# A change to a kernel

A Trainium2 kernel in raw Bass. Each change is traced through the code before it is run; then its result is given, and at the end why.

## The inputs

From the reference program:

~~~python
kernel_name = 'mk_cond_seq_d2_seqx_r4_1e7ce3'
~~~

The reference program's inputs, by name, type and shape:

~~~text
x: float32 [8, 256, 256]
cond_1024: float32 [8, 256]
mask_BxSxSx11_ik0: int32 [8, 256, 256, 11]
L0_cond_W_self: float32 [256, 512]
L0_cond_b_self: float32 [256]
L0_cond_w_bias: float32 [11]
L0_cond_b_bias: float32 []
L0_cond_Wq: float32 [2, 256, 256]
L0_cond_bq: float32 [2, 256]
L0_cond_Wk: float32 [2, 256, 256]
L0_cond_bk: float32 [2, 256]
L0_cond_Wout: float32 [2, 16, 16, 256]
L0_cond_bout: float32 [2, 256]
L1_cond_Wm: float32 [256, 1536]
L1_cond_bm: float32 [1536]
L1_cond_Lam_re: float32 [64]
L1_cond_Lam_im: float32 [64]
L1_cond_B_re: float32 [64, 256]
L1_cond_B_im: float32 [64, 256]
L1_cond_C_re: float32 [256, 64]
L1_cond_C_im: float32 [256, 64]
L1_cond_D_diag: float32 [256]
L1_cond_log_step: float32 [64]
L1_cond_Wc: float32 [256, 512]
L1_cond_bc: float32 [512]
L1_cond_W1: float32 [256, 1024]
L1_cond_b1: float32 [1024]
L1_cond_W2: float32 [1024, 256]
L1_cond_b2: float32 [256]
~~~

## The kernel

This version passes the check below. Parts that the changes do not touch are left out, as marked.

~~~python
from contextlib import ExitStack
import numpy as np
import concourse.bass as bass
from concourse import mybir
F32 = mybir.dt.float32
F32R = mybir.dt.float32r
I32 = mybir.dt.int32
ALU = mybir.AluOpType
ACT = mybir.ActivationFunctionType
AX_X = mybir.AxisListType.X
P = 128
B = 8
N = 256
F = 256
KT = F // P
NT = N // P
# ... lines 17 to 19 left out
M = 20
L = 11
HM = H * M
HB = P // G
CH = 6
CR = CH * M
# ... lines 26 to 28 left out
KV = B * M
GB = 4
GR = GB * M
S = 64
FF = 4 * F
FT = FF // P
# ... lines 35 to 50 left out
C_SIGN = C_TIME + N
# ... lines 52 to 90 left out
def build(nc, dram):
    ctx = ExitStack()
    with ctx:
        def sb(name, shape, dt=F32):
            return ctx.enter_context(nc.sbuf_tensor(name, shape, dt))
        def sem(name):
            return ctx.enter_context(nc.semaphore(name))
        def f32(ap):
            return ap.bitcast(F32)
# ... lines 100 to 103 left out
        gsel_r = sb("gsel_r", [P, GB, CR], F32R)
# ... lines 105 to 109 left out
        w1 = stage[:, 0:2].rearrange("p a (b n) -> p (a b) n", n=FF)
        w2 = stage[:, 2:4].rearrange("p a (b n) -> p (a b) n", n=F)
        wself_h, wself_l = sb("wself_h", [P, KT, F], F32R), sb("wself_l", [P, KT, F], F32R)
        wq_h, wq_l = sb("wq_h", [P, KT, D * F], F32R), sb("wq_l", [P, KT, D * F], F32R)
        gl_h, gl_l = sb("gl_h", [P, FT, N], F32R), sb("gl_l", [P, FT, N], F32R)
        wk_h, wk_l, wout_h, wout_l = (g[:, k * FT // 2:(k + 1) * FT // 2].rearrange("p (k a) n -> p k (a n)", k=KT)
                                      for g in (gl_h, gl_l) for k in range(2))
        w1_h, w1_l = sb("w1_h", [P, KT, FF], F32R), sb("w1_l", [P, KT, FF], F32R)
        w2_h, w2_l = sb("w2_h", [P, FT, F], F32R), sb("w2_l", [P, FT, F], F32R)
        NMOD = 8 * KT
        late = sb("late", [P, KT * NMOD * P])
        wmod = late[:, :].rearrange("p (k n) -> p k n", k=KT)
# ... lines 122 to 124 left out
        condT = sb("condT", [P, KT, P])
        rows = sb("rows", [1, F + D * F])
        small = sb("small", [P, 2 * D * KT + NMOD + FT + 2 * KT])
        bq, bk, bmod, b12 = (small[:, a:b] for a, b in (
            (0, D * KT), (D * KT, 2 * D * KT), (2 * D * KT, 2 * D * KT + NMOD),
            (2 * D * KT + NMOD, 2 * D * KT + NMOD + FT + 2 * KT)))
        lbias = sb("lbias", [P, L + 1])
        wbias, bbias = lbias[:, 0:L], lbias[:, L:L + 1]
        xkv = sb("xkv", [P, KT, KV])
        xkv_h, xkv_l = sb("xkv_h", [P, KT, KV], F32R), sb("xkv_l", [P, KT, KV], F32R)
        nzkv = sb("nzkv", [P, KV], F32R)
# ... lines 136 to 142 stand in the diff
        sc = sb("sc", [P, 40])
        sci = sb("sci", [P, 1], I32)
        bri = sb("bri", [P, 2, F])
        bw = sb("bw", [P, 2, F])
        bt = sb("bt", [P, 3, F])
        bwT = sb("bwT", [P, KT, 2, P])
        cri = sb("cri", [P, 2, F])
        cw = sb("cw", [P, 2, F])
# ... lines 151 to 155 left out
        xT = sb("xT", [P, KT, N])
        x = sb("x", [P, NT, F])
        adj = sb("adj", [P, NT * D * M, L], I32)
        x_h, x_l = sb("x_h", [P, KT, N], F32R), sb("x_l", [P, KT, N], F32R)
# ... lines 160 to 197 left out
        sign = const[:, C_SIGN:C_SIGN + 1]
        fh, fl = v(6), v(7)
        kr, ki, kis, krs = v(23), v(24), v(26), v(27)
        tb = [v[:, k] for v in (res, y2_kept, uT) for k in range(2)]
        ps = ctx.enter_context(nc.psum_tensor("ps", [P, 8, 512], F32))
        ROWS, FEAT, SCORE, PROB, B6, B7 = 0, 1, 2, 4, 6, 7
        VO = PROB, B7
        def bank(n, *dims):
            size = int(np.prod(dims))
            return ps[:, n, 0:size] if len(dims) == 1 else ps[:, n, 0:size].rearrange(
                "p (a b) -> p a b", a=dims[0])
        s_const, s_wselfq, s_rows, s_small, s_lam, s_bri, s_cri, s_wmod = (sem(n) for n in (
            "const_loaded", "wselfq_loaded", "rows_loaded", "small_loaded", "lam_loaded", "b_loaded",
            "c_loaded", "wmod_loaded"))
# ... lines 212 to 214 left out
        high = sem("high_parts")
        low, low_mlp = sem("low_parts"), sem("low_parts_mlp")
        at = {n: k + 1 for k, n in enumerate(split_order)}
        parts = {"wself": (wself, wself_h, wself_l), "xkv": (xkv, xkv_h, xkv_l), "wk": (wk, wk_h, wk_l),
                 "wq": (wq, wq_h, wq_l), "wout": (wout, wout_h, wout_l), "w1": (w1, w1_h, w1_l),
                 "w2": (w2, w2_h, w2_l)}
        cleared, consts_r, cond_ready, qw_ready, kv_sums, nzkv_ready = (sem(n) for n in (
# ... lines 222 to 224 left out
        vo_ready, vo_hs, vo_ls, vo_spread, vo_copied = (sem(n) for n in (
            "vo_ready", "vo_h_ready", "vo_l_ready", "vo_spread", "vo_copied"))
        mod_ready, mod_copied, params_step = sem("mod_ready"), sem("mod_copied"), sem("params_ready")
        s5_step, turns, rot_ready, bw_ready, cw_ready, bwt_ready, bwt_copied = (sem(n) for n in (
            "s5_step", "turns_ready", "rot_ready", "bw_ready", "cw_ready", "bwt_ready", "bwt_copied"))
        tables_step, weights_step = sem("tables_step"), sem("weights_step")
        turn_parts, b_scales = sem("turn_parts_ready"), sem("b_scales_ready")
        s_xT, s_x, s_adj, s_out = (sem(n) for n in ("xT_loaded", "x_loaded", "adj_loaded", "out_stored"))
        x_high, x_low = sem("x_high"), sem("x_low")
# ... lines 234 to 242 left out
        pt_ready, pt_copied, attended, y_ready = (sem(n) for n in (
# ... lines 244 to 258 left out
        def waited(eng, signal, value):
            if not (isinstance(value, int) and value <= 0):
                eng.wait_ge(signal, value)
        def stepper(eng, chain):
            count = {}
            def step(ins, signal=chain):
                count[signal.name] = count.get(signal.name, 0) + 1
                ins.then_inc(signal, 1)
# ... lines 267 to 273 stand in the diff
            turn(None, None, B - 1, B - 2)
            turn(None, None, None, B - 1)
        @block.sync
        def _(sp):
            def load_xT(u):
                waited(sp, x_low, u)
                sp.dma_start(xT[:], dram["xT"][bass.ds(u, 1)].rearrange("b p k n -> (b p) k n")).then_inc(s_xT, 16)
            def load_adj(u):
                waited(sp, counted, u)
                waited(sp, label_floats, u)
                sp.dma_start(adj[:], dram["adj"][bass.ds(u, 1)].rearrange("b p t l -> (b p) t l")).then_inc(s_adj, 16)
            def load_x(u):
                waited(sp, y_ready, u)
# ... lines 287 to 297 left out
            for name in ("wk", "wq"):
                sp.dma_start(parts[name][0][:], dram[name]).then_inc(loaded[name], 16)
# ... lines 300 to 325 left out
        def _(pool):
# ... lines 327 to 341 left out
            def x_parts(u):
                pool.wait_ge(x_high, u + 1)
                pool.tensor_tensor(x_l[:], xT[:], f32(x_h[:]), ALU.subtract).then_inc(x_low, 1)
            def label_weights(u):
                pool.wait_ge(label_floats, u + 1)
                pool.tensor_tensor(weighed[:], weighed[:], wbias[:].unsqueeze(1).broadcast_to([P, NT * D * M, L]),
                                   ALU.mult).then_inc(label_weighed, 1)
            def key_blocks(u):
                waited(pool, scored, NT * u)
                keys = kh[:, :, bass.ds(u * M, M)]
                pool.tensor_tensor(kbd[:], keys.unsqueeze(2).broadcast_to([P, D * KT, HB, M]),
                                   const[:, C_KMASK:C_KMASK + HB].unsqueeze(1).unsqueeze(3)
# ... lines 354 to 359 stand in the diff
                                   ALU.mult).then_inc(vbd_ready, 1)
            def probabilities(u, t):
                pool.wait_ge(inverted, NT * u + t + 1)
                pool.tensor_tensor(soft[:, t], soft[:, t], srec[:, t].unsqueeze(2).broadcast_to([P, D * H, M]),
                                   ALU.mult).then_inc(probs_ready, 1)
            def rstd_of(u, k):
                pool.wait_ge(mv_s[k], NT * u + NT)
                pool.tensor_tensor(veps[:, k], mv[:, k, :, 1], eps[:], ALU.add).then_inc(veps_s[k], 1)
                pool.wait_ge(veps_s[k], u + 1)
                pool.tensor_tensor(rstd[:, k], veps[:, k], half[:], ALU.pow).then_inc(rstd_s[k], 1)
                pool.wait_ge(rstd_s[k], u + 1)
                pool.tensor_tensor(mrs[:, k], mv[:, k, :, 0], rstd[:, k], ALU.mult).then_inc(mrs_s[k], 1)
            def take_s5_params(u):
                waited(pool, a_ready, KT * u)
                pool.tensor_copy(cur_a[:], par_a[:, bass.ds(u, 1), :].rearrange("p b k -> p (b k)")).then_inc(cur_a_s, 1)
            def take_mlp_params(u):
                waited(pool, m_ready, KT * u)
                pool.tensor_copy(cur_f[:], par_f[:, bass.ds(u, 1), 0:4].rearrange("p b k -> p (b k)")).then_inc(cur_f_s, 1)
            def take_gate(u):
                pool.wait_ge(ff_copied, KT * (GIVEN + u))
                pool.tensor_copy(cur_g[:], par_f[:, bass.ds(u, 1), 4:8].rearrange("p b k -> p (b k)")).then_inc(cur_g_s, 1)
            def skip_term(u):
# ... lines 382 to 397 stand in the diff
                if ub is not None:
# ... lines 399 to 407 stand in the diff
                    rstd_of(ub, 1)
                if un is not None:
                    x_parts(un)
                if ua is not None:
                    rstd_of(ua, 0)
# ... lines 413 to 425 left out
            for part in (PI2_H, PI2_M, PI2_L):
                step(pool.tensor_scalar(w, n, part, None, ALU.mult))
                step(pool.tensor_tensor(th, th, w, ALU.subtract))
            step(pool.tensor_scalar(r, th, 1.0 / TWO_PI, None, ALU.mult))
            step(pool.tensor_scalar(fh, r, 4096.0, ROUND, ALU.mult, ALU.add))
            step(pool.tensor_scalar(fh, fh, ROUND, 1.0 / 4096, ALU.subtract, ALU.mult))
            step(pool.tensor_tensor(fl, r, fh, ALU.subtract), turn_parts)
            pool.wait_ge(kh_copied, D * KT)
            pool.wait_ge(s_const, 16)
# ... lines 435 to 445 stand in the diff
            step(pool.tensor_tensor(nr, a, cs, ALU.mult))
            step(pool.tensor_scalar(nr, nr, 1.0, None, ALU.subtract))
# ... lines 448 to 450 left out
            step(pool.tensor_tensor(den, den, e, ALU.add))
# ... lines 452 to 456 left out
            step(pool.tensor_tensor(ki, ki, e, ALU.subtract))
            step(pool.memset(c2, -1.0))
            step(pool.tensor_tensor(den, den, c2, ALU.pow))
            step(pool.tensor_tensor(kr, kr, den, ALU.mult))
            step(pool.tensor_tensor(ki, ki, den, ALU.mult))
# ... lines 462 to 472 stand in the diff
            def tokens_high(u):
                act.wait_ge(s_xT, 16 * u + 16)
                waited(act, feat_ready, u)
                act.activation(x_h[:], xT[:], ACT.Copy).then_inc(x_high, 1)
            def label_float(u):
                act.wait_ge(s_adj, 16 * u + 16)
                waited(act, label_sums, u)
                act.activation(weighed[:], adj[:], ACT.Copy).then_inc(label_floats, 1)
            def features_high(u):
                act.wait_ge(feat_ready, u + 1)
                act.activation(sf_h[:], bank(FEAT, KT, N), ACT.Copy).then_inc(feat_h, 1)
            def queries(u, d):
                act.wait_ge(q_ready, D * u + d + 1)
                for k in range(KT):
                    act.activation(qT[:, d, k], bank(ROWS + d, KT, N)[:, k], ACT.Identity,
                                   bias=bq[:, d * KT + k:d * KT + k + 1]).then_inc(q_copied, 1)
            def additive(u):
                act.wait_ge(addt_ready, u + 1)
                act.activation(addT[:], bank(PROB + 1, NT, P), ACT.Copy).then_inc(addt_copied, 1)
            def exponentials(u, t):
                act.wait_ge(shifted_s, NT * u + t + 1)
                act.activation(soft[:, t], soft[:, t], ACT.Exp).then_inc(exped, 1)
            def transposed(u, t):
                act.wait_ge(pt_ready, NT * u + t + 1)
                act.activation(pT[0:CR, t], ps[0:CR, PROB:PROB + D, 0:NC * P], ACT.Copy).then_inc(pt_copied, 1)
            def s5_input(u):
                act.wait_ge(lnt_ready[0], u + 1)
                act.wait_ge(cur_a_s, u + 1)
                for k in range(KT):
                    act.activation(uT[:, k], bank(B6, KT, N)[:, k], ACT.Identity, bias=cur_a[:, 2 + k:3 + k],
                                   scale=cur_a[:, k:k + 1]).then_inc(u_ready, 1)
            def mlp_input(u):
                act.wait_ge(lnt_ready[1], u + 1)
                act.wait_ge(cur_f_s, u + 1)
                waited(act, m_ls, u)
                for k in range(KT):
                    act.activation(mt[:, k], bank(B6, KT, N)[:, k], ACT.Identity, bias=cur_f[:, 2 + k:3 + k],
                                   scale=cur_f[:, k:k + 1]).then_inc(m_ready, 1)
            def gelus(u, q):
                if q == 0:
                    act.wait_ge(ff_ready, KT * (GIVEN + u))
                act.wait_ge(h_ready, FT // 2 * u + q + 1)
# ... lines 515 to 517 left out
                act.wait_ge(gelu_s, FT * u + 2 * q + 2)
                act.activation(gl_h[:, 2 * q:2 * q + 2], gl[:, 2 * q:2 * q + 2], ACT.Copy).then_inc(gl_hs, 1)
            def mlp_output(u):
                act.wait_ge(cur_g_s, u + 1)
                for k in range(KT):
# ... lines 523 to 551 stand in the diff
                    label_float(un)
                    tokens_high(un)
# ... lines 554 to 571 stand in the diff
            act.dma_start(small[:], dram["small"]).then_inc(s_small, 16)
            act.dma_start(lbias[:], dram["lbias"].broadcast_to([P, L + 1])).then_inc(s_small, 16)
            high_part("wself")
            high_part("xkv")
            tokens_high(0)
            high_part("wk")
            act.dma_start(bri[:], dram["b_ri"]).then_inc(s_bri, 16)
            act.dma_start(cri[:], dram["c_ri"]).then_inc(s_cri, 16)
            act.wait_ge(skv_ready, 1)
            act.activation(skv_h[:], bank(SCORE, KT, KV), ACT.Copy).then_inc(skv_hs, 1)
# ... lines 582 to 589 left out
            label_float(0)
            high_part("wout")
            queries(0, 0)
            queries(0, 1)
            act.wait_ge(turns, 2)
# ... lines 595 to 618 stand in the diff
            def three(out, wh, wl, xh, xl, first, last):
                pe.matmul(out, wh, xh, start=first, stop=False, skip_group_check=True)
                pe.matmul(out, wh, xl, start=False, stop=False, skip_group_check=True)
                return pe.matmul(out, wl, xh, start=False, stop=last, skip_group_check=True)
            def rowsums(u):
                pe.wait_ge(x_high, u + 1)
                pe.wait_ge(x_low, u + 1)
                waited(pe, q_copied, D * KT * u)
                for k in range(KT):
                    for part in (x_h, x_l):
                        last = pe.matmul(bank(ROWS, N), ones_r[:], part[:, k], start=k == 0 and part is x_h,
                                         stop=k == KT - 1 and part is x_l)
                last.then_inc(row_sums, 1)
            def features(u):
                waited(pe, y_ready, u)
# ... lines 634 to 639 left out
                for f in range(KT):
                    last = pe.matmul(bank(FEAT, KT, N)[:, f], qw[:, f * P:(f + 1) * P], nz[:], start=False,
                                     stop=f == KT - 1, skip_group_check=True)
                last.then_inc(feat_ready, 1)
            def queries(u, d):
# ... lines 645 to 647 left out
                for f in range(KT):
                    cols = slice(d * F + f * P, d * F + (f + 1) * P)
                    for k in range(KT):
                        last = three(bank(ROWS + d, KT, N)[:, f], wq_h[:, k, cols], wq_l[:, k, cols],
                                     sf_h[:, k], sf_l[:, k], k == 0, k == KT - 1)
                last.then_inc(q_ready, 1)
            def additive(u):
                pe.wait_ge(add_ready, 2 * u + 2)
                waited(pe, pt_copied, NT * u)
                for t in range(NT):
                    last = pe.transpose(bank(PROB + 1, NT, P)[:, t], addn[:, t].rearrange("p d m -> p (d m)"), ident)
                last.then_inc(addt_ready, 1)
            def scores(u, t):
# ... lines 661 to 714 left out
            def s5_in(u):
                pe.wait_ge(u_ready, KT * u + KT)
                for s in range(2):
                    for k in range(KT):
                        last = pe.matmul(bank(B6, 2, N)[:, s], bwT[:, k, s], uT[:, k], start=k == 0,
                                         stop=k == KT - 1)
                last.then_inc(bu_ready, 1)
            def s5_out(u):
                pe.wait_ge(cz_s, u + 1)
                for f in range(KT):
                    for s in range(2):
                        last = pe.matmul(bank(B6, KT, N)[:, f], cw[:, s, f * P:(f + 1) * P], cz[:, s],
                                         start=s == 0, stop=s == 1)
                last.then_inc(c_ready, 1)
            def s5_transposes(u):
                pe.wait_ge(a_ready, KT * (u + 1))
                for t in range(NT):
                    for k in range(KT):
                        last = pe.transpose(bank(B6, NT, F)[:, t, k * P:(k + 1) * P],
                                            aT[:, k, t * P:(t + 1) * P], ident)
                last.then_inc(at_ready, 1)
            def mlp_up(u, q):
# ... lines 737 to 741 left out
                if q >= 2:
                    pe.wait_ge(gelu_s, FT * u + 2 * q - 2)
                for j in range(2):
                    cols = slice((2 * q + j) * P, (2 * q + j + 1) * P)
                    for k in range(KT):
                        last = three(bank((PROB, B7)[q % 2], 2, N)[:, j], w1_h[:, k, cols],
                                     w1_l[:, k, cols], m_h[:, k], m_l[:, k], k == 0, k == KT - 1)
                last.then_inc(h_ready, 1)
            def mlp_down(u, q, ua):
                if q == 0 and ua is not None:
                    pe.wait_ge(shifted_s, NT * ua + 1)
                pe.wait_ge(gl_hs, FT // 2 * u + q + 1)
                pe.wait_ge(gl_ls, FT // 2 * u + q + 1)
                for f in range(KT):
                    cols = slice(f * P, (f + 1) * P)
                    for k in (2 * q, 2 * q + 1):
                        last = three(ps[:, SCORE + f, 0:N], w2_h[:, k, cols], w2_l[:, k, cols], gl_h[:, k],
                                     gl_l[:, k], k == 0, k == FT - 1)
                    if q == FT // 2 - 1:
                        last.then_inc(ff_ready, 1)
            def mlp_transposes(u):
                for k in range(KT):
                    pe.wait_ge(ff_copied, KT * (GIVEN + u) + k + 1)
                    for t in range(NT):
# ... lines 766 to 790 stand in the diff
                    s5_out(ub)
                if ua is not None:
# ... lines 793 to 819 stand in the diff
            for k in range(KT):
                pe.matmul(bank(B6, F), condT[:, k], wselfq[:, k], start=k == 0, stop=False)
            pe.wait_ge(s_rows, 16)
            pe.wait_ge(s_const, 16)
            pe.matmul(bank(B6, F), const[0:1, C_ROW:C_ROW + P], rows[:, 0:F], start=False, stop=True)\
                .then_inc(cond_ready, 1)
            pe.wait_ge(high, at["xkv"])
            pe.wait_ge(low, at["xkv"])
            for k in range(KT):
                for part in (xkv_h, xkv_l):
                    last = pe.matmul(bank(B7, KV), ones_r[:], part[:, k], start=k == 0 and part is xkv_h,
                                     stop=k == KT - 1 and part is xkv_l)
            last.then_inc(kv_sums, 1)
            rowsums(0)
            for f in range(KT):
# ... lines 835 to 837 left out
                if f == 0:
                    pe.wait_ge(qw_ready, 3)
                    pe.wait_ge(nzkv_ready, 4)
                last = pe.matmul(out, qw[:, cols], nzkv[:], start=False, stop=True, skip_group_check=True)
            last.then_inc(skv_ready, 1)
            features(0)
            pe.wait_ge(high, at["wk"])
            pe.wait_ge(low, at["wk"])
            pe.wait_ge(skv_hs, 1)
            pe.wait_ge(skv_ls, 1)
            for d in range(D):
                for f in range(KT):
                    cols = slice(d * F + f * P, d * F + (f + 1) * P)
                    for k in range(KT):
                        last = three(bank(SCORE + 1 + d, KT, KV)[:, f], wk_h[:, k, cols], wk_l[:, k, cols],
                                     skv_h[:, k], skv_l[:, k], k == 0, k == KT - 1)
                last.then_inc(kh_ready, 1)
            pe.wait_ge(high, at["wq"])
# ... lines 856 to 881 stand in the diff
            scores(0, 1)
            pe.wait_ge(high, at["wout"])
            pe.wait_ge(low, at["wout"])
            pe.wait_ge(kh_copied, D * KT)
            for g in range(B // GB):
                out, keys = ps[0:GR, VO[g], :], slice(g * GR, (g + 1) * GR)
                for k in range(KT):
# ... lines 889 to 919 stand in the diff
            def nonzero(u):
                dve.wait_ge(row_sums, u + 1)
                dve.tensor_scalar(nz[0:64], ps[0:64, ROWS, 0:N], 0.0, const[0:64, bass.ds(u + C_BSEL, 1)],
                                  ALU.not_equal, ALU.mult).then_inc(nz_ready, 1)
            def features_low(u):
                dve.wait_ge(feat_h, u + 1)
                dve.tensor_tensor(sf_l[:], bank(FEAT, KT, N), f32(sf_h[:]), ALU.subtract).then_inc(feat_l, 1)
            def label_counts(u):
                dve.wait_ge(s_adj, 16 * u + 16)
                dve.tensor_reduce(count[:], adj[:], AX_X, ALU.add).then_inc(counted, 1)
            def label_biases(u):
# ... lines 931 to 933 left out
                dve.tensor_reduce(vbias[:], weighed[:], AX_X, ALU.add).then_inc(label_sums, 1)
# ... lines 935 to 940 left out
                waited(dve, addt_ready, u)
                dve.tensor_copy(addn[:, :, :, 0:M].bitcast(F32R), addv[:]).then_inc(add_ready, 1)
                dve.wait_ge(add_ready, 2 * u + 1)
                dve.tensor_tensor(addn[:, :, :, M:2 * M].bitcast(F32R), addv[:], addn[:, :, :, 0:M],
                                  ALU.subtract).then_inc(add_ready, 1)
            def shift(u, t):
# ... lines 947 to 954 left out
            def sums(u, t):
                dve.wait_ge(exped, NT * u + t + 1)
                dve.tensor_reduce(ssum[:, t], soft[:, t], AX_X, ALU.add).then_inc(summed, 1)
                dve.wait_ge(summed, NT * u + t + 1)
                dve.reciprocal(srec[:, t], ssum[:, t]).then_inc(inverted, 1)
            def residual(u):
                dve.wait_ge(attended, u + 1)
                dve.wait_ge(s_x, 16 * u + 16)
                dve.scalar_tensor_tensor(out=y[:], in0=bank(FEAT, NT, F), scalar=0.0, in1=x[:], op0=ALU.max,
                                         op1=ALU.add).then_inc(y_ready, 1)
            def statistics(u, n):
                v = (y, y2)[n]
                dve.wait_ge((y_ready, y2_ready)[n], u + 1)
                for t in range(NT):
                    dve.bn_stats(st[:, n, t], v[:, t]).then_inc(stats_s[n], 1)
            def aggregate(u, n, op):
                dve.wait_ge(stats_s[n], NT * u + NT)
                op()
                for t in range(NT):
                    dve.bn_aggr(mv[:, n, t], st[:, n, t]).then_inc(mv_s[n], 1)
            def normalize(u, n):
                v = (y, y2)[n]
                dve.wait_ge(mrs_s[n], u + 1)
                for t in range(NT):
                    dve.tensor_scalar(ln[:, n, t], v[:, t], rstd[:, n, t:t + 1], mrs[:, n, t:t + 1],
                                      ALU.mult, ALU.subtract).then_inc(ln_s[n], 1)
            def scan(u):
# ... lines 982 to 991 left out
            def gated(u):
                dve.wait_ge(c_ready, u + 1)
                dve.wait_ge(gdu_ready, u + 1)
                for k in range(KT):
                    dve.scalar_tensor_tensor(out=aT[:, k], in0=bank(B6, KT, N)[:, k], scalar=cur_a[:, 4 + k:5 + k],
                                             in1=gdu[:, k], op0=ALU.mult, op1=ALU.add).then_inc(a_ready, 1)
            def s5_residual(u):
                dve.wait_ge(at_ready, u + 1)
                waited(dve, y2_copied, u)
                dve.tensor_tensor(y2[:], bank(B6, NT, F), y[:], ALU.add).then_inc(y2_ready, 1)
            def mlp_high(u):
                dve.wait_ge(m_ready, KT * u + KT)
                waited(dve, h_ready, FT // 2 * u)
                dve.tensor_copy(m_h[:], mt[:]).then_inc(m_hs, 1)
            def mlp_low(u):
                dve.wait_ge(m_hs, u + 1)
                dve.tensor_tensor(m_l[:], mt[:], f32(m_h[:]), ALU.subtract).then_inc(m_ls, 1)
            def gelu_low(u, q):
                dve.wait_ge(gl_hs, FT // 2 * u + q + 1)
                two = slice(2 * q, 2 * q + 2)
                dve.tensor_tensor(gl_l[:, two], gl[:, two], f32(gl_h[:, two]), ALU.subtract).then_inc(gl_ls, 1)
            def result(u):
                dve.wait_ge(fft_ready, u + 1)
                dve.wait_ge(s_out, 16 * (GIVEN + u))
                dve.tensor_tensor(res[:], bank(B7, NT, F), y2_kept[:], ALU.add).then_inc(res_ready, 1)
            def turn(un, ua, ub, uc):
                if ua is not None:
# ... lines 1019 to 1035 stand in the diff
                    gated(ub)
# ... lines 1037 to 1044 stand in the diff
                    aggregate(ub, 1, lambda: None if ua is None else sums(ua, 1))
                    normalize(ub, 1)
                if un is not None:
# ... lines 1048 to 1063 stand in the diff
                dve.tensor_tensor(part_l[:], whole[:], f32(part_h[:]), ALU.subtract).then_inc(low, 1)
            low_part("wself")
            low_part("xkv")
            dve.wait_ge(x_high, 1)
            dve.tensor_tensor(x_l[:], xT[:], f32(x_h[:]), ALU.subtract).then_inc(x_low, 1)
            dve.wait_ge(cond_ready, 1)
            dve.tensor_copy(qw[:], bank(B6, F)).then_inc(qw_ready, 1)
            dve.wait_ge(qw_ready, 1)
            for r in (32, 96):
                dve.tensor_tensor(qw[r:r + 32], ps[r:r + 32, B6, 0:F], f32(qw[r:r + 32]), ALU.subtract)\
                    .then_inc(qw_ready, 1)
# ... lines 1075 to 1087 left out
            dve.tensor_tensor(skv_l[:], bank(SCORE, KT, KV), f32(skv_h[:]), ALU.subtract).then_inc(skv_ls, 1)
# ... lines 1089 to 1107 left out
            dve.tensor_copy(rep_r[:].rearrange("p d k -> p (d k)"), const[:, C_REP:C_REP + D * HM]).then_inc(consts_r, 1)
# ... lines 1109 to 1111 left out
            dve.tensor_copy(gsel_r[:].rearrange("p b k -> p (b k)"), const[:, C_GSEL:C_GSEL + GB * CR])\
                .then_inc(consts_r, 1)
            shift(0, 0)
            shift(0, 1)
            for g in range(B // GB):
                sums(0, g)
                dve.wait_ge(vo_hs, g + 1)
# ... lines 1119 to 1125 stand in the diff
            dve.wait_ge(mod_copied, 1)
            shift_a, scale_a, gate_a, shift_f, scale_f, gate_f, scale_c, shift_c = (
                mod[:, KT * j:KT * j + KT] for j in range(8))
            pa = [par_a[:, :, KT * j:KT * j + KT].rearrange("p b k -> p k b") for j in range(4)]
            pf = [par_f[:, :, KT * j:KT * j + KT].rearrange("p b k -> p k b") for j in range(4)]
            per_feature = lambda j: b12[:, j:j + KT].unsqueeze(2).broadcast_to([P, KT, B])
# ... lines 1132 to 1134 left out
            step(dve.tensor_tensor(pa[3], gate_a, per_feature(FT + KT), ALU.mult))
            step(dve.tensor_scalar(pt[:, 0], scale_f, 1.0, None, ALU.add))
            step(dve.tensor_scalar(pt[:, 1], scale_c, 1.0, None, ALU.add))
            step(dve.tensor_tensor(pf[0], pt[:, 0], pt[:, 1], ALU.mult))
            step(dve.tensor_tensor(pt[:, 2], shift_c, pt[:, 0], ALU.mult))
# ... lines 1140 to 1160 stand in the diff
           L1_cond_Lam_re, L1_cond_Lam_im, L1_cond_B_re, L1_cond_B_im, L1_cond_C_re, L1_cond_C_im,
           L1_cond_D_diag, L1_cond_log_step, L1_cond_Wc, L1_cond_bc, L1_cond_W1, L1_cond_b1, L1_cond_W2,
           L1_cond_b2):
# ... lines 1164 to 1209 left out
~~~

## The check

Each version is built for the chip and then run in the instruction-level simulator with its race detector on. The run must end, and the outputs must be finite and agree with the reference within bounds. A version can fail by a data race, a semaphore race, a deadlock, NaN or inf, wrong values, a read of memory that it has not written, or a refusal by the build. The simulator fills memory that was never written with NaN and refuses most reads of bytes that still belong to an earlier tile.

## Change 1, to the kernel above

~~~diff
--- before.py
+++ after.py
@@ -136,7 +136,7 @@
         qw = sb("qw", [P, F], F32R)
         skv_h, skv_l = sb("skv_h", [P, KT, KV], F32R), sb("skv_l", [P, KT, KV], F32R)
         kh = sb("kh", [P, D * KT, KV])
-        vo_h, vo_l = (w2_l[:, k * FT // 2:(k + 1) * FT // 2].rearrange("p (g a) n -> p g (a n)", g=B // GB)
+        vo_h, vo_l = (gl_h[:, k * FT // 2:(k + 1) * FT // 2].rearrange("p (g a) n -> p g (a n)", g=B // GB)
                       for k in range(2))
         vo_all = sb("vo_all", [P, B, D * F])
         lam = sb("lam", [P, 3])
@@ -267,7 +267,6 @@
                 eng.wait_ge(signal, count[signal.name])
             return step
         def all_turns(eng, turn):
-            turn(2, 1, 0, None)
             with eng.Fori(0, B - 3) as i:
                 turn(i + 3, i + 2, i + 1, i)
             turn(None, B - 1, B - 2, B - 3)
@@ -354,6 +353,7 @@
                                    .broadcast_to([P, D * KT, HB, M]), ALU.mult).then_inc(kbd_ready, 1)
             def value_blocks(u):
                 waited(pool, attended, u)
+                pool.wait_ge(vo_copied, u + 1)
                 pool.tensor_tensor(vbd[0:CR, :, :], vo_all[0:CR, bass.ds(u, 1), :]
                                    .rearrange("p b (d f) -> p (b d) f", d=D),
                                    const[0:CR, C_VMASK:C_VMASK + F].unsqueeze(1).broadcast_to([CR, D, F]),
@@ -382,16 +382,11 @@
                 pool.wait_ge(u_ready, KT * u + KT)
                 pool.tensor_tensor(gdu[:], uT[:], cur_a[:, 6:6 + KT].unsqueeze(2).broadcast_to([P, KT, N]), ALU.mult)\
                     .then_inc(gdu_ready, 1)
-            def mlp_low_part(name):
-                whole, part_h, part_l = parts[name]
-                pool.wait_ge(high, at[name])
-                pool.tensor_tensor(part_l[:], whole[:], f32(part_h[:]), ALU.subtract).then_inc(low_mlp, 1)
             def turn(un, ua, ub, uc):
                 if ub is not None:
                     take_s5_params(ub)
                     take_mlp_params(ub)
-                if uc is not None:
-                    take_gate(uc)
+                take_gate(uc)
                 if ua is not None:
                     label_weights(ua)
                     key_blocks(ua)
@@ -399,9 +394,6 @@
                     skip_term(ub)
                 if ua is not None:
                     value_blocks(ua)
-                if uc is None:
-                    mlp_low_part("w2")
-                if ua is not None:
                     probabilities(ua, 0)
                     probabilities(ua, 1)
                 if ub is not None:
@@ -435,11 +427,12 @@
             key_blocks(0)
             pool.wait_ge(s_small, 16 * 2)
             label_weights(0)
-            pool.wait_ge(vo_copied, 1)
+            pool.wait_ge(high, at["w1"])
+            pool.tensor_tensor(w1_l[:], w1[:], f32(w1_h[:]), ALU.subtract).then_inc(low_mlp, 1)
+            probabilities(0, 0)
+            probabilities(0, 1)
             pool.wait_ge(s_const_late, 16)
             value_blocks(0)
-            probabilities(0, 0)
-            probabilities(0, 1)
             pool.wait_ge(rot_ready, 2)
             cs, sn = rot[:, 0, 1:2], rot[:, 1, 1:2]
             nr, ni, den, e, c2 = v(20), v(21), v(22), v(25), v(28)
@@ -462,11 +455,19 @@
             step(pool.tensor_tensor(kis, ki, sign, ALU.mult))
             step(pool.tensor_tensor(krs, kr, sign, ALU.mult))
             step(pool.tensor_scalar(krs, krs, -1.0, None, ALU.mult), b_scales)
-            mlp_low_part("w1")
             rstd_of(0, 0)
-            x_parts(1)
-            pool.wait_ge(vo_copied, B)
+            label_weights(1)
+            key_blocks(1)
+            value_blocks(1)
             pool.wait_ge(params_step, 11)
+            take_s5_params(0)
+            take_mlp_params(0)
+            skip_term(0)
+            probabilities(1, 0)
+            probabilities(1, 1)
+            rstd_of(0, 1)
+            x_parts(2)
+            rstd_of(1, 0)
             all_turns(pool, turn)
         @block.scalar
         def _(act):
@@ -523,29 +524,28 @@
                     act.wait_ge(ff_ready, KT * (GIVEN + u) + k + 1)
                     act.activation(ffT[:, k], ps[:, SCORE + k, 0:N], ACT.Identity, bias=cur_g[:, 2 + k:3 + k],
                                    scale=cur_g[:, k:k + 1]).then_inc(ff_copied, 1)
+            def copy_values(b):
+                act.wait_ge(vo_spread, b + 1)
+                act.activation(vo_all[0:CR, b], ps[0:CR, B7, :], ACT.Copy).then_inc(vo_copied, 1)
             def keep_y2(u):
                 act.wait_ge(y2_ready, u + 1)
                 act.wait_ge(res_ready, GIVEN + u)
                 act.activation(y2_kept[:], y2[:], ACT.Copy).then_inc(y2_copied, 1)
             def turn(un, ua, ub, uc):
-                if uc is not None:
-                    gelus(uc, 0)
+                if ua is None and ub is not None:
+                    s5_input(ub)
+                gelus(uc, 0)
                 if ua is not None:
                     features_high(ua)
-                if ub is not None:
                     s5_input(ub)
-                if uc is None:
-                    high_part("w2")
-                else:
-                    gelus(uc, 1)
-                    keep_y2(uc)
+                gelus(uc, 1)
+                keep_y2(uc)
                 if ua is not None:
                     queries(ua, 0)
                     queries(ua, 1)
                     additive(ua)
-                if uc is not None:
-                    gelus(uc, 2)
-                    gelus(uc, 3)
+                gelus(uc, 2)
+                gelus(uc, 3)
                 if ua is not None:
                     exponentials(ua, 0)
                 if un is not None:
@@ -554,18 +554,15 @@
                 if ua is not None:
                     exponentials(ua, 1)
                     transposed(ua, 0)
+                mlp_output(uc)
+                if ua is not None:
                     transposed(ua, 1)
                 if ub is not None:
                     mlp_input(ub)
-                if uc is not None:
-                    mlp_output(uc)
             def high_part(name):
                 whole, part_h, _ = parts[name]
                 act.wait_ge(loaded[name], 16)
                 act.activation(part_h[:], whole[:], ACT.Copy).then_inc(high, 1)
-            def copy_values(b):
-                act.wait_ge(vo_spread, b + 1)
-                act.activation(vo_all[0:CR, b], ps[0:CR, (B7, B6)[b % 2], :], ACT.Copy).then_inc(vo_copied, 1)
             act.dma_start(wselfq[:], dram["wselfq"]).then_inc(s_wselfq, 16)
             act.dma_start(condT[:], dram["condT"]).then_inc(s_cond, 16)
             act.dma_start(rows[:], dram["rows"]).then_inc(s_rows, 16)
@@ -595,24 +592,39 @@
             for k in range(2):
                 act.activation(rot[:, k], tb[4 + k], ACT.Sin, scale=SIN_SCALE).then_inc(rot_ready, 1)
             additive(0)
+            high_part("w1")
             exponentials(0, 0)
             exponentials(0, 1)
             for g in range(B // GB):
                 act.wait_ge(vo_ready, g + 1)
                 act.activation(vo_h[0:GR, g], ps[0:GR, VO[g], :], ACT.Copy).then_inc(vo_hs, 1)
             copy_values(0)
-            high_part("w1")
             transposed(0, 0)
             transposed(0, 1)
-            copy_values(1)
-            copy_values(2)
-            copy_values(3)
             tokens_high(1)
             label_float(1)
+            copy_values(1)
+            high_part("w2")
+            features_high(1)
             act.wait_ge(bwt_ready, 1)
-            act.activation(bwT[:].rearrange("p k s q -> p (k s q)"), ps[:, 7, :], ACT.Copy).then_inc(bwt_copied, 1)
-            for b in range(4, B):
-                copy_values(b)
+            act.activation(bwT[:].rearrange("p k s q -> p (k s q)"), ps[:, PROB, :], ACT.Copy).then_inc(bwt_copied, 1)
+            queries(1, 0)
+            queries(1, 1)
+            additive(1)
+            s5_input(0)
+            copy_values(2)
+            exponentials(1, 0)
+            copy_values(3)
+            exponentials(1, 1)
+            label_float(2)
+            tokens_high(2)
+            copy_values(4)
+            transposed(1, 0)
+            copy_values(5)
+            transposed(1, 1)
+            copy_values(6)
+            mlp_input(0)
+            copy_values(7)
             all_turns(act, turn)
         @block.tensor
         def _(pe):
@@ -766,25 +778,36 @@
                         last = pe.transpose(bank(B7, NT, F)[:, t, k * P:(k + 1) * P],
                                             ffT[:, k, t * P:(t + 1) * P], ident)
                 last.then_inc(fft_ready, 1)
+            def spread(b):
+                if b == 0:
+                    pe.wait_ge(consts_r, 3)
+                    pe.wait_ge(vo_hs, B // GB)
+                    pe.wait_ge(vo_ls, B // GB)
+                waited(pe, vo_copied, b)
+                out = ps[0:CR, B7, :]
+                pe.matmul(out, gsel_r[0:GR, b % GB], vo_h[0:GR, b // GB], start=True, stop=False)
+                pe.matmul(out, gsel_r[0:GR, b % GB], vo_l[0:GR, b // GB], start=False, stop=True)\
+                    .then_inc(vo_spread, 1)
             def turn(un, ua, ub, uc):
-                if uc is not None:
-                    mlp_up(uc, 0)
                 if ua is not None:
                     rowsums(ua)
+                mlp_up(uc, 0)
+                if ua is not None:
                     features(ua)
+                    mlp_up(uc, 1)
                 if ub is not None:
                     ln_transposes(ub, 0)
-                if uc is not None:
-                    mlp_up(uc, 1)
-                if ub is not None:
-                    s5_in(ub)
                 if ua is not None:
                     queries(ua, 0)
                     queries(ua, 1)
+                    s5_in(ub)
                     additive(ua)
-                if uc is not None:
-                    mlp_up(uc, 2)
-                    mlp_up(uc, 3)
+                else:
+                    mlp_up(uc, 1)
+                    if ub is not None:
+                        s5_in(ub)
+                mlp_up(uc, 2)
+                mlp_up(uc, 3)
                 if ua is not None:
                     scores(ua, 0)
                 if ub is not None:
@@ -793,27 +816,28 @@
                     scores(ua, 1)
                 if ub is not None:
                     s5_transposes(ub)
-                if uc is not None:
-                    mlp_down(uc, 0, ua)
-                    mlp_down(uc, 1, ua)
+                mlp_down(uc, 0, ua)
+                mlp_down(uc, 1, ua)
                 if ua is not None:
                     own_features(ua)
                     prob_transposes(ua, 0)
-                if uc is not None:
-                    mlp_down(uc, 2, ua)
+                mlp_down(uc, 2, ua)
+                mlp_down(uc, 3, ua)
                 if ua is not None:
                     prob_transposes(ua, 1)
                     attend(ua, 0)
+                mlp_transposes(uc)
                 if ub is not None:
                     ln_transposes(ub, 1)
                 if ua is not None:
                     attend(ua, 1)
-                if uc is not None:
-                    mlp_down(uc, 3, ua)
-                    mlp_transposes(uc)
-                else:
-                    pe.wait_ge(high, at["w2"])
-                    pe.wait_ge(low_mlp, 2)
+            def modulations(tiles):
+                for j in tiles:
+                    for k in range(KT):
+                        last = pe.matmul(bank(B6, NMOD, B)[:, j], wmod[:, k, j * P:(j + 1) * P],
+                                         condT[:, k, 0:B], start=k == 0, stop=k == KT - 1, skip_group_check=True)
+                if j == NMOD - 1:
+                    last.then_inc(mod_ready, 1)
             pe.wait_ge(cleared, 4)
             pe.wait_ge(s_cond, 16)
             pe.wait_ge(s_wselfq, 16)
@@ -856,26 +880,9 @@
             pe.wait_ge(low, at["wq"])
             queries(0, 0)
             queries(0, 1)
-            def spread(b):
-                if b == 0:
-                    pe.wait_ge(consts_r, 3)
-                    pe.wait_ge(vo_hs, B // GB)
-                    pe.wait_ge(vo_ls, B // GB)
-                if b >= 2:
-                    pe.wait_ge(vo_copied, b - 1)
-                if b == 1:
-                    pe.wait_ge(mod_copied, 1)
-                out = ps[0:CR, (B7, B6)[b % 2], :]
-                pe.matmul(out, gsel_r[0:GR, b % GB], vo_h[0:GR, b // GB], start=True, stop=False)
-                pe.matmul(out, gsel_r[0:GR, b % GB], vo_l[0:GR, b // GB], start=False, stop=True)\
-                    .then_inc(vo_spread, 1)
-            def modulations(tiles):
-                for j in tiles:
-                    for k in range(KT):
-                        last = pe.matmul(bank(B6, NMOD, B)[:, j], wmod[:, k, j * P:(j + 1) * P],
-                                         condT[:, k, 0:B], start=k == 0, stop=k == KT - 1, skip_group_check=True)
-                if j == NMOD - 1:
-                    last.then_inc(mod_ready, 1)
+            pe.wait_ge(s_wmod, 16)
+            pe.wait_ge(qw_ready, 3)
+            modulations(range(0, NMOD // 2))
             additive(0)
             pe.wait_ge(consts_r, 2)
             scores(0, 0)
@@ -889,31 +896,49 @@
                     three(out, skv_h[:, k, keys], skv_l[:, k, keys], wout_h[:, k], wout_l[:, k], k == 0, False)
                 pe.matmul(out, const[0:1, C_ONE:C_ONE + GR], rows[:, F:F + D * F], start=False, stop=True,
                           skip_group_check=True).then_inc(vo_ready, 1)
-            pe.wait_ge(s_wmod, 16)
-            pe.wait_ge(qw_ready, 3)
-            modulations(range(0, NMOD // 2))
             own_features(0)
             spread(0)
             prob_transposes(0, 0)
+            prob_transposes(0, 1)
+            attend(0, 0)
+            attend(0, 1)
+            spread(1)
+            rowsums(1)
+            features(1)
             modulations(range(NMOD // 2, NMOD))
-            prob_transposes(0, 1)
-            spread(1)
-            attend(0, 0)
-            spread(2)
-            attend(0, 1)
-            spread(3)
             pe.wait_ge(bw_ready, 2)
-            pe.wait_ge(vo_copied, 4)
+            pe.wait_ge(pt_copied, NT)
             for k in range(KT):
                 for s in range(2):
-                    last = pe.transpose(ps[:, B7, (2 * k + s) * P:(2 * k + s + 1) * P], bw[:, s, k * P:(k + 1) * P],
+                    last = pe.transpose(ps[:, PROB, (2 * k + s) * P:(2 * k + s + 1) * P], bw[:, s, k * P:(k + 1) * P],
                                         ident)
             last.then_inc(bwt_ready, 1)
+            queries(1, 0)
+            queries(1, 1)
+            additive(1)
+            pe.wait_ge(mod_copied, 1)
+            ln_transposes(0, 0)
+            spread(2)
+            scores(1, 0)
             pe.wait_ge(bwt_copied, 1)
-            for b in range(4, B):
-                spread(b)
-            pe.wait_ge(vo_copied, B)
+            s5_in(0)
+            spread(3)
+            scores(1, 1)
             pe.wait_ge(cw_ready, 2)
+            s5_out(0)
+            spread(4)
+            own_features(1)
+            prob_transposes(1, 0)
+            s5_transposes(0)
+            spread(5)
+            prob_transposes(1, 1)
+            attend(1, 0)
+            spread(6)
+            ln_transposes(0, 1)
+            attend(1, 1)
+            spread(7)
+            pe.wait_ge(high, at["w2"])
+            pe.wait_ge(low_mlp, 2)
             all_turns(pe, turn)
         @block.vector
         def _(dve):
@@ -1019,17 +1044,14 @@
                     nonzero(ua)
                 if ub is not None:
                     normalize(ub, 0)
-                if uc is not None:
-                    gelu_low(uc, 0)
+                gelu_low(uc, 0)
                 if ua is not None:
                     features_low(ua)
                     label_biases(ua)
-                if uc is not None:
-                    gelu_low(uc, 1)
+                gelu_low(uc, 1)
                 if ub is not None:
                     scan(ub)
-                if uc is not None:
-                    gelu_low(uc, 2)
+                gelu_low(uc, 2)
                 if ua is not None:
                     shift(ua, 0)
                 if ub is not None:
@@ -1037,8 +1059,7 @@
                 if ua is not None:
                     sums(ua, 0)
                     shift(ua, 1)
-                if uc is not None:
-                    gelu_low(uc, 3)
+                gelu_low(uc, 3)
                 if ub is not None:
                     s5_residual(ub)
                     statistics(ub, 1)
@@ -1048,16 +1069,13 @@
                     label_counts(un)
                 if ub is not None:
                     mlp_high(ub)
-                if ua is not None:
+                    mlp_low(ub)
+                if ua is None:
+                    result(uc)
+                else:
                     residual(ua)
                     statistics(ua, 0)
-                if ub is not None:
-                    if ua is None:
-                        mlp_low(ub)
-                    else:
-                        aggregate(ua, 0, lambda: mlp_low(ub))
-                if uc is not None:
-                    result(uc)
+                    aggregate(ua, 0, lambda: result(uc))
             def low_part(name):
                 whole, part_h, part_l = parts[name]
                 dve.wait_ge(high, at[name])
@@ -1119,7 +1137,28 @@
                 dve.tensor_tensor(vo_l[0:GR, g], ps[0:GR, VO[g], :], f32(vo_h[0:GR, g]), ALU.subtract)\
                     .then_inc(vo_ls, 1)
             label_counts(1)
+            dve.wait_ge(x_high, 2)
+            dve.tensor_tensor(x_l[:], xT[:], f32(x_h[:]), ALU.subtract).then_inc(x_low, 1)
+            residual(0)
+            statistics(0, 0)
+            aggregate(0, 0, lambda: None)
             step = stepper(dve, params_step)
+            nonzero(1)
+            step = stepper(dve, weights_step)
+            dve.wait_ge(b_scales, 1)
+            dve.wait_ge(s_bri, 16)
+            step(dve.tensor_scalar(bt[:, 0], bri[:, 0], kr, None, ALU.mult))
+            step(dve.tensor_scalar(bt[:, 1], bri[:, 1], kis, None, ALU.mult))
+            step(dve.tensor_tensor(bw[:, 0], bt[:, 0], bt[:, 1], ALU.add), bw_ready)
+            step(dve.tensor_scalar(bt[:, 2], bri[:, 0], ki, None, ALU.mult))
+            step(dve.tensor_scalar(bt[:, 1], bri[:, 1], krs, None, ALU.mult))
+            step(dve.tensor_tensor(bw[:, 1], bt[:, 2], bt[:, 1], ALU.add), bw_ready)
+            dve.wait_ge(s_cri, 16)
+            step(dve.tensor_scalar(cw[:, 0], cri[:, 0], sign, -2.0, ALU.mult, ALU.mult), cw_ready)
+            step(dve.tensor_scalar(cw[:, 1], cri[:, 1], -2.0, None, ALU.mult), cw_ready)
+            features_low(1)
+            normalize(0, 0)
+            label_biases(1)
             dve.wait_ge(mod_ready, 1)
             dve.tensor_tensor(mod[:], bank(B6, NMOD, B), bmod[:].unsqueeze(2).broadcast_to([P, NMOD, B]),
                               ALU.add).then_inc(mod_copied, 1)
@@ -1140,21 +1179,22 @@
             step(dve.tensor_tensor(pf[1], pt[:, 2], shift_f, ALU.add))
             step(dve.tensor_copy(pf[2], gate_f))
             step(dve.tensor_tensor(pf[3], gate_f, per_feature(FT), ALU.mult))
-            step = stepper(dve, weights_step)
-            dve.wait_ge(b_scales, 1)
-            dve.wait_ge(s_bri, 16)
-            step(dve.tensor_scalar(bt[:, 0], bri[:, 0], kr, None, ALU.mult))
-            step(dve.tensor_scalar(bt[:, 1], bri[:, 1], kis, None, ALU.mult))
-            step(dve.tensor_tensor(bw[:, 0], bt[:, 0], bt[:, 1], ALU.add), bw_ready)
-            step(dve.tensor_scalar(bt[:, 2], bri[:, 0], ki, None, ALU.mult))
-            step(dve.tensor_scalar(bt[:, 1], bri[:, 1], krs, None, ALU.mult))
-            step(dve.tensor_tensor(bw[:, 1], bt[:, 2], bt[:, 1], ALU.add), bw_ready)
-            dve.wait_ge(s_cri, 16)
-            step(dve.tensor_scalar(cw[:, 0], cri[:, 0], sign, -2.0, ALU.mult, ALU.mult), cw_ready)
-            step(dve.tensor_scalar(cw[:, 1], cri[:, 1], -2.0, None, ALU.mult), cw_ready)
-            residual(0)
-            statistics(0, 0)
-            aggregate(0, 0, lambda: None)
+            shift(1, 0)
+            scan(0)
+            sums(1, 0)
+            shift(1, 1)
+            gated(0)
+            s5_residual(0)
+            statistics(0, 1)
+            aggregate(0, 1, lambda: sums(1, 1))
+            normalize(0, 1)
+            label_counts(2)
+            dve.wait_ge(high, at["w2"])
+            dve.tensor_tensor(w2_l[:], w2[:], f32(w2_h[:]), ALU.subtract).then_inc(low_mlp, 1)
+            mlp_high(0)
+            residual(1)
+            statistics(1, 0)
+            aggregate(1, 0, lambda: mlp_low(0))
             all_turns(dve, turn)
 def kernel(x, cond_1024, mask_BxSxSx11_ik0, L0_cond_W_self, L0_cond_b_self, L0_cond_w_bias, L0_cond_b_bias,
            L0_cond_Wq, L0_cond_bq, L0_cond_Wk, L0_cond_bk, L0_cond_Wout, L0_cond_bout, L1_cond_Wm, L1_cond_bm,
~~~

### Trace

1. Inventory, in diff order.
   - `vo_h, vo_l` move from `w2_l` to `gl_h`.
   - `all_turns` loses `turn(2, 1, 0, None)`.
   - Pool: `value_blocks` waits `vo_copied` at u + 1; `mlp_low_part` goes; the w1 low part comes early. Turn 0 is written out: batch 1 work, `take_s5_params(0)`, `skip_term(0)`, `x_parts(2)`.
   - Act: `copy_values` uses bank B7 only; w1 and w2 high parts move; `bwT` is copied from PROB; turn 0 is written out.
   - PE: `spread` uses B7 only; the first modulations come before `additive(0)`; bwt transposes go to PROB; the first turn is inline.
   - DVE: x_l for batch 1, the residual, the weights block (`weights_step`) moved above the modulation block (`params_step`), the w2 low part, first turn inline.

2. Does `vo_h` in `gl_h` overwrite live weights? From the generator, `wk_h` is `gl_h[:, 0:4]` and `wk_l` is `gl_h[:, 4:8]`; `wout_*` are in `gl_l`. `vo_h` is written after `act.wait_ge(vo_ready, g + 1)`. That increment sits on a PE matmul issued after all wk matmuls, and the Trainium skill's TensorE page has matmuls complete in program order. `vo_l` follows `vo_hs`, which follows `vo_ready`. The wk bytes are dead by then.

3. Can `gelus(0, 0)` overwrite `vo_h` while a spread reads it? It waits `h_ready` >= 1, from `mlp_up(0, 0)`, issued on PE after `spread(7)`. Ordered.

4. Bank B7: `spread(0)` waits `vo_hs` 2 and `vo_ls` 2, so both readers of VO[1] = B7 are finished. `spread(b)` waits `vo_copied` b; for b = 1 that is 1, for b = 7 it is 7. Each copy is complete before its bank is rewritten.

5. Bank B6: the first modulations wait `qw_ready` 3, which covers the DVE reads of `bank(B6, F)`. `ln_transposes(0, 0)` comes after `pe.wait_ge(mod_copied, 1)`. Each j group runs k = 0, 1 back to back, so a later start that clears bits harms no open sum. The bank is free of conflict here.

6. Bank PROB for the bwt transposes: `pe.wait_ge(pt_copied, NT)` means 2, so batch 0 probability readers are finished. The later probability writers come behind in PE order; `pe.wait_ge(bwt_copied, 1)` precedes `prob_transposes(1, 0)`. The copy on Act is ahead of its own later work.

7. `low_mlp` now has one increment from Pool (w1) and one from DVE (w2). The printed wait is for 2, which needs both. `at["w1"]` and `at["w2"]` keep the order w1, then w2 on Act. `x_low`: DVE gives 1 and 2, Pool gives 3 behind `x_high` 3, which needs `s_xT` 48, and `load_xT(2)` waits `x_low` 2. One increment per level.

8. Pool in the new prologue: the w1 low part waits `high`, raised by Act after `additive(0)`; `probabilities(0, t)` wait `inverted` 1 and 2 from `sums(0, g)`; `value_blocks(0)` waits `vo_copied` 1. Pool then computes the `kr`, `ki` chain, raises `b_scales`, does `rstd_of(0, 0)` and batch 1 masks, and reaches `pool.wait_ge(params_step, 11)`.

9. Who raises `params_step`? `stepper(eng, chain)` returns a `step` whose default signal is its chain. In the old DVE code the order is `step = stepper(dve, params_step)`, the mod block with its `step(...)` calls, then `step = stepper(dve, weights_step)` and the bw and cw calls. In the new code the order is `step = stepper(dve, params_step)`, `nonzero(1)`, `step = stepper(dve, weights_step)`, the bw and cw calls, `features_low(1)`, `normalize(0, 0)`, `label_biases(1)`, the mod copy, then the parameter `step(...)` calls. The name `step` is still bound to the `weights_step` closure there.

10. Could an omitted line rebind it? Lines 1132 to 1134 stand between `per_feature` and `pa[3]` and are unchanged. The printed parameter steps are pa[3], pt 0, pt 1, pf[0], pt 2, pf[1], pf[2], pf[3]: eight. The threshold is 11, so the three omitted lines account for exactly three steps, those of pa[0], pa[1] and pa[2]. No room is left for a rebinding, and none was needed in the old order.

11. Values by hand: the weights block gives `weights_step` 4 (bt 0, bt 1, bt 2, bt 1; the others carry `bw_ready` and `cw_ready`). The eleven parameter steps carry no explicit signal, so they raise `weights_step` from 4 to 15. `params_step` stays 0.

12. Consequence: Pool stops for ever at `params_step` >= 11. `take_s5_params(0)` never issues, so `cur_a_s` stays 0 and Act blocks in `s5_input(0)` at `act.wait_ge(cur_a_s, 1)`. PE blocks in `s5_in(0)` on `u_ready` 2. DVE blocks in `scan(0)` or soon after, at the latest in `gated(0)` on `c_ready`, since `s5_out(0)` is behind `s5_in(0)`. No printed line elsewhere increments `params_step`.

13. Remaining places. The SP turn code and the other aliases of `late` are in omitted lines, so whether the removed turn reaches SP, or an early write lands on `wmod`, is not decided here. `value_blocks` in the loop waits at most `vo_copied` 8, which `copy_values(7)` would supply.

14. Weighing: the printed bank and buffer moves are ordered by waits. The rebound `step` starves `params_step` on every schedule, in the prologue, before any output of the loop. A race hidden in omitted aliases is only possible. The forecast is a hang with Pool waiting for 11 on a semaphore that stays 0.

Verdict before the run: it deadlocks (chance of passing: 4 in 100).

### Result

The version deadlocked.

~~~text
DeadlockException: Deadlock detected!
simulate(): machine quiescent with 66 timeline(s) still parked — deadlock:
  core 0 I-1123: parked on SemWait { wait: SyncWait { sync_type: semaphore, id: 201, ant_name: Some("u_ready"), wait_mode: sem_ge_imm, wait_value: Some(2), wait_reg: None }, receive_overhead_ns: 29 }
  core 0 I-2185: parked on SemWait { wait: SyncWait { sync_type: semaphore, id: 203, ant_name: Some("bu_ready"), wait_mode: sem_ge_imm, wait_value: Some(1), wait_reg: None }, receive_overhead_ns: 7 }
[cut]
~~~

## Trying a fix

Steps 9 to 12 found it: `u_ready` 2 is `s5_in(0)`, `bu_ready` 1 likely `scan(0)`; the message is cut. `params_step` must be rebound after the weights block. PE also lost its `vo_copied` wait for B, leaving `copy_values(7)` unordered before `mlp_up(0, 1)` in printed lines.

~~~diff
--- before.py
+++ after.py
@@ -940,4 +940,5 @@
             pe.wait_ge(high, at["w2"])
             pe.wait_ge(low_mlp, 2)
+            pe.wait_ge(vo_copied, B)
             all_turns(pe, turn)
         @block.vector
@@ -1143,5 +1144,4 @@
             statistics(0, 0)
             aggregate(0, 0, lambda: None)
-            step = stepper(dve, params_step)
             nonzero(1)
             step = stepper(dve, weights_step)
@@ -1160,4 +1160,5 @@
             normalize(0, 0)
             label_biases(1)
+            step = stepper(dve, params_step)
             dve.wait_ge(mod_ready, 1)
             dve.tensor_tensor(mod[:], bank(B6, NMOD, B), bmod[:].unsqueeze(2).broadcast_to([P, NMOD, B]),
~~~

The eleven parameter steps now raise `params_step` to 11, so Pool issues `take_s5_params(0)` and the chain through `u_ready` and `bu_ready` moves. The restored wait for B keeps the last read of B7 ahead of `mlp_up(0, 1)`; Act reaches `copy_values(7)` without later PE work, so it adds no cycle. Left-out aliases of `late` and the SP turns could still hide a second fault, which keeps the odds moderate. Chance of passing: 70 in 100.

The patched version passed the check.

The pass confirms that `params_step` now reaches 11 and the prologue completes; the patched version was not run on a chip. The rebinding cures the deadlock. No run tested `pe.wait_ge(vo_copied, B)` alone: whether B7 needs it rests on left-out lines of `mlp_up` and `features`. It also holds `rowsums(2)`, `mlp_up(0, 0)` and `features(2)` until `copy_values(7)` is complete. The reading of `bu_ready` 1 as `scan(0)` guessed at left-out lines.

## Why change 1 failed

The code decides this: `step` is a Python name, and a call without a named signal increments the chain that the latest `stepper` received. Before the change, `step = stepper(dve, params_step)` stood ahead of the parameter block and `weights_step` was bound only after it, which kept the two chains apart. The printed part of the message shows two waits that follow from this one, and not Pool's own wait on `params_step`. A chip would hang too: no printed line of the changed code raises `params_step`, and the Trainium skill's "Debugging Trainium Hangs" names unsatisfiable semaphore waits as a cause.

The trace in hindsight. The forecast was right, and step 9 decided it by following which closure `step` names.

Step 4 claims too much: "Each copy is complete before its bank is rewritten." The waits for b = 1 to 7 protect copies 0 to 6 only. After `copy_values(7)` the next B7 writer is `mlp_up(0, 1)`, and no printed wait orders it; some lines of `mlp_up` and `features` are left out. Step 14 repeats the claim in "the printed bank and buffer moves are ordered by waits". The patched version puts `pe.wait_ge(vo_copied, B)` before the loop, which orders copy 7 as well. The failing order was not run past the deadlock, so the results do not settle whether it races.

Step 10 inferred three omitted parameter steps from the threshold 11; eight are printed. The total of 15 in step 11 rests on that. Step 12 on `scan(0)` rested on left-out lines; the parked wait agrees. The doubt in step 13 about SP and the aliases of `late` produced no failure in the patched version's run.

To carry over. When blocks that share a rebound helper such as `step` are reordered, check for each call which semaphore it now raises, by its named signal or by the latest binding. Then count, for that semaphore and for the one that the call raised before, the increments against every wait.
